# A change to a kernel

A Trainium2 kernel in raw Bass. Each change is traced through the code before it is run; then its result is given, and at the end why.

## The inputs

From the reference program:

~~~python
kernel_name = 'mk_perceiver_d1_seqx_r8_2a6f53'
~~~

The reference program's inputs, by name, type and shape:

~~~text
x: float32 [32, 64, 256]
ctx_2048: float32 [32, 1601, 256]
mask_BxS2_bk0: bool [32, 1601]
L0_attn_in_proj_w: float32 [1344, 256]
L0_attn_conv_w: float32 [768, 1, 4]
L0_attn_conv_b: float32 [768]
L0_attn_dt_bias: float32 [64]
L0_attn_A_log: float32 [64]
L0_attn_D: float32 [64]
L0_attn_norm_w: float32 [512]
L0_attn_out_proj_w: float32 [256, 512]
L0_ffn_gate_weight: float32 [32, 256]
L0_ffn_gate_up_proj: float32 [32, 192, 256]
L0_ffn_down_proj: float32 [32, 256, 96]
~~~

## The kernel

This version passes the check below. Parts that the changes do not touch are left out, as marked.

~~~python
from contextlib import ExitStack
import concourse.bass as bass
from concourse import mybir
F32 = mybir.dt.float32
I32 = mybir.dt.int32
U32 = mybir.dt.uint32
U8 = mybir.dt.uint8
ALU = mybir.AluOpType
ACT = mybir.ActivationFunctionType
AX = mybir.AxisListType
P = 128
D = 256
KD = D // P
B, SEQ, CTX = 32, 64, 1601
TOK = B * SEQ
TILES = TOK // P
TB = P // SEQ
CHUNKS = -(-CTX // P)
LAST = CHUNKS - 1
LAST_ROWS = CTX - LAST * P
INTER, STATE, HEADS, HD, TAPS = 512, 128, 64, 8, 4
CONV = INTER + 2 * STATE
CB = CONV // P
IB = INTER // P
PROJ = INTER + CONV + HEADS
LEVELS = (32, 16, 8, 4, 2, 1)
NL = len(LEVELS)
EXPERTS, TOP, EI, KEEP = 32, 8, 96, 0.8
GE = 4
GROUPS = EXPERTS // GE
GW = GE * EI
HB = GW // P
# ... lines 33 to 39 stand in the diff
        def sem(name):
            return stack.enter_context(nc.semaphore(name))
        fresh = []
        def loop_sem(name):
            fresh.append(sem(name))
            return fresh[-1]
        def start_loop_sems(eng):
            for s in fresh:
                eng.sem_inc(s, 1)
            fresh.clear()
        bank = [stack.enter_context(nc.psum_tensor(f"bank{n}", [P, 512], F32)) for n in range(8)]
        ident = sb("ident", [P, P])
        ones = sb("ones", [P, P])
        level_sum = sb("level_sum", [P, NL, P])
        level_mask = sb("level_mask", [P, NL, P])
        expert_no = sb("expert_no", [P, EXPERTS, TOP])
        minus_half = sb("minus_half", [P, TILES])
        w_in_sb = sb("w_in_sb", [P, KD, PROJ])
        w_out_sb = sb("w_out_sb", [P, IB, D])
        w_router_sb = sb("w_router_sb", [P, KD, EXPERTS])
        conv_w_sb = sb("conv_w_sb", [P, CB, TAPS])
        conv_b_sb = sb("conv_b_sb", [P, CB])
        dt_bias_sb = sb("dt_bias_sb", [P, HEADS])
        neg_a = sb("neg_a", [P, HEADS])
        half_d = sb("half_d", [P, HEADS])
        norm_sb = sb("norm_sb", [P, IB])
        x_all = sb("x_all", [P, TILES, D])
        xt_all = sb("xt_all", [P, TILES, D])
        dt_all = sb("dt_all", [P, TILES, HEADS])
        adt_all = sb("adt_all", [P, TILES, HEADS])
        comb_all = sb("comb_all", [P, TILES, EXPERTS])
        xn = sb("xn", [P, D])
        xt = sb("xt", [P, KD, P])
        stats = sb("stats", [P, 6])
        moments = sb("moments", [P, 2])
        var_eps = sb("var_eps", [P, 1])
        rstd = sb("rstd", [P, 1])
        phase = stack.enter_context(ExitStack())
        def tmp(name, shape, dt=F32):
            return phase.enter_context(nc.sbuf_tensor(name, shape, dt))
        CW = TB * D + TB * (D + 1)
        chunks = tmp("chunks", [P, 2, CHUNKS, CW])
        ctx_t_sb = [[chunks[:, p, c, 0:TB * D].rearrange("p (b k m) -> p b k m", b=TB, k=KD)
                     for c in range(CHUNKS)] for p in range(2)]
        ctx_sb = [[chunks[:, p, c, TB * D:CW].rearrange("p (b d) -> p b d", b=TB)
                   for c in range(CHUNKS)] for p in range(2)]
        mask_u8 = tmp("mask_u8", [P, CHUNKS, B], U8)
# ... lines 87 to 134 stand in the diff
        rows_ready = loop_sem("rows_ready")
# ... lines 136 to 141 stand in the diff
        ln2_stats = loop_sem("ln2_stats")
        ln2_moments = loop_sem("ln2_moments")
        ln2_var = loop_sem("ln2_var")
        ln2_rstd = loop_sem("ln2_rstd")
        ln2_normed = loop_sem("ln2_normed")
        ln2_turned = loop_sem("ln2_turned")
# ... lines 148 to 159 stand in the diff
                start_loop_sems(sp)
# ... lines 161 to 189 stand in the diff
                pool.memset(ones[:], 1.0).then_inc(ones_set, 1)
                pool.memset(minus_half[:], -0.5).then_inc(half_set, 1)
                for p in range(2):
                    for c in range(CHUNKS):
                        last = pool.memset(ctx_sb[p][c][:, :, D:D + 1], 1.0)
                last.then_inc(ones_col, 1)
                pool.wait_ge(half_set, 1)
                pool.wait_ge(ln1_step, 3)
                pool.tensor_tensor(rstd1[:], var1[:], minus_half[:], ALU.pow).then_inc(ln1_rstd, 1)
                with pool.Fori(0, TILES) as t:
                    pool.wait_ge(ln2_var, after(t + 1))
                    pool.tensor_tensor(rstd[:], var_eps[:], minus_half[:, 0:1], ALU.pow).then_inc(ln2_rstd, 1)
                    pool.wait_ge(ln2_ready, after(t + 1))
                    pool.tensor_copy(xt_all[:, t, :], xt[:].rearrange("p k m -> p (k m)")).then_inc(xt_kept, 1)
# ... lines 204 to 218 stand in the diff
                last.then_inc(ln1_step, 1)
                dve.wait_ge(ln1_step, 1)
                for t in range(TILES):
                    last = dve.bn_aggr(moments1[:, t, :], stats1[:, t, :])
                last.then_inc(ln1_step, 1)
# ... lines 224 to 406 stand in the diff
        phase = stack.enter_context(ExitStack())
        step_abs = tmp("step_abs", [P, TILES * HEADS])
        step_exp = tmp("step_exp", [P, TILES * HEADS])
        step_log = tmp("step_log", [P, TILES * HEADS])
        z_abs = sem("z_abs")
        z_exp = sem("z_exp")
        z_log = sem("z_log")
        a_exp = sem("a_exp")
        step_done = sem("step_done")
        gu_loaded = sem("gu_loaded")
        down_loaded = sem("down_loaded")
        dt_flat = dt_all[:].rearrange("p t h -> p (t h)")
        conv = tmp("conv", [P, CB, P])
        conv_tanh = tmp("conv_tanh", [P, CB, P])
        act2 = tmp("act2", [P, CB, P])
        decay = tmp("decay", [P, NL, HEADS])
# ... lines 423 to 425 left out
        own = tmp("own", [P, HEADS])
# ... lines 427 to 434 left out
        y_sum = tmp("y_sum", [P, 1])
# ... lines 436 to 512 left out
        xr_kept = sem("xr_kept")
# ... lines 514 to 516 left out
        with nc.Block() as block:
            @block.sync
            def _(sp):
                start_loop_sems(sp)
        with nc.Block() as block:
            @block.sync
            def _(sp):
                for n, e in enumerate(range(0, EXPERTS, 8)):
                    sp.dma_start(w_gu_sb[:, :, e:e + 8, :],
                                 w_gu.rearrange("(k p) e f -> p k e f", p=P)[:, :, e:e + 8, :]).then_inc(gu_loaded, 16)
                sp.dma_start(w_down_sb[:], w_down.rearrange("(n p) d -> p n d", p=P)).then_inc(down_loaded, 16)
            @block.scalar
            def _(act):
                act.activation(neg_a[:], neg_a[:], ACT.Exp).then_inc(a_exp, 1)
                act.activation(step_abs[:], dt_flat, ACT.Abs).then_inc(z_abs, 1)
                act.wait_ge(z_abs, 1)
# ... lines 533 to 538 stand in the diff
                    act.copy(xs[:].rearrange("p k m -> p (k m)"), xt_all[:, t, :]).then_inc(xs_ready, 1)
                    act.wait_ge(conv_projected, after(t + 1))
                    act.wait_ge(conv_acted, after(t))
                    for m in CONV_ORDER:
                        act.activation(conv[:, m, :], ps_conv_block(m), ACT.Identity, bias=conv_b_sb[:, m:m + 1],
                                       scale=conv_w_sb[:, m, TAPS - 1:TAPS]).then_inc(conv_first, 1)
                    act.wait_ge(decay_summed, after(t + 1))
                    act.activation(decay[:], ps_decay, ACT.Exp).then_inc(decay_ready, 1)
                    act.wait_ge(conv_step, after((t + 1) * (TAPS - 1) * CB))
                    act.activation(conv_tanh[:], conv[:], ACT.Tanh, scale=0.5).then_inc(conv_tanhed, 1)
                    act.wait_ge(gate_projected, after(t + 1))
                    act.activation(gate_tanh[:], ps_gate[:], ACT.Tanh, scale=0.5).then_inc(gate_tanhed, 1)
                    act.wait_ge(y_gated_ready, after(t + 1))
                    act.activation(y_square[:], y_gated[:], ACT.Square, accum_out=y_sum[:]).then_inc(y_summed, 1)
                    act.wait_ge(y_turned, after(t + 1))
                    act.copy(yt[:], ps_yt).then_inc(yt_ready, 1)
                    act.wait_ge(ln3_turned, after(t + 1))
                    act.copy(xr[:], ps_x3).then_inc(xr_ready, 1)
                    act.wait_ge(xr_ready, after(t + 1))
                    waited(act)
                    act.copy(xt_all[:, t, :], xr[:].rearrange("p k m -> p (k m)")).then_inc(xr_kept, 1)
                    act.wait_ge(router_step, after(t * ROUTER_STEPS + 1))
                    act.activation(r_exp[:], ps_logit, ACT.Exp, bias=r_max[:, 0:1], accum_out=r_sum[:]
                                   ).then_inc(r_exped, 1)
            @block.gpsimd
            def _(pool):
                with pool.Fori(0, TILES) as t:
                    pool.wait_ge(decay_ready, after(t + 1))
                    pool.wait_ge(xdt_ready, after(t + 1))
                    for j in range(NL - 1):
                        pool.tensor_tensor(by_head(xdec[:, j, :]), by_head(xdt[:]), spread(decay[:, j, :]),
                                           ALU.mult).then_inc(xdec_ready, 1)
# ... lines 571 to 693 left out
            def _(pe):
                pe.wait_ge(step_done, 6 + IB)
                with pe.Fori(0, TILES) as t:
# ... lines 697 to 699 left out
                    for m in range(CB):
                        for k in range(KD):
                            last = pe.matmul(ps_conv_block(m), w_in_sb[:, k, INTER + m * P:INTER + (m + 1) * P],
# ... lines 703 to 705 left out
                    for k in range(KD):
                        last = pe.matmul(ps_gate[:], xs[:, k, :], w_in_sb[:, k, 0:INTER],
# ... lines 708 to 710 left out
                    for j in range(NL):
                        last = pe.matmul(ps_decay[:, j, :], level_sum[:, j, :], adt_all[:, t, :],
# ... lines 713 to 716 left out
                    for m in range(IB):
                        last = pe.transpose(ps_x[:, m * P:(m + 1) * P], act2[:, m, :], ident[:])
# ... lines 719 to 732 left out
                    for m in range(IB):
                        last = pe.transpose(ps_yt[:, m, :], y_gated[:, m * P:(m + 1) * P], ident[:])
                    last.then_inc(y_turned, 1)
                    pe.wait_ge(yt_ready, after(t + 1))
                    for m in range(IB):
                        last = pe.matmul(ps_mix, yt[:, m, :], w_out_sb[:, m, :], start=(m == 0), stop=(m == IB - 1))
                    last.then_inc(mixed, 1)
                    pe.wait_ge(ln3_normed, after(t + 1))
                    for k in range(KD):
                        last = pe.transpose(ps_x3[:, k, :], xn[:, k * P:(k + 1) * P], ident[:])
                    last.then_inc(ln3_turned, 1)
                    pe.wait_ge(xr_ready, after(t + 1))
                    for k in range(KD):
                        last = pe.matmul(ps_logit, xr[:, k, :], w_router_sb[:, k, :], start=(k == 0), stop=(k == KD - 1))
                    last.then_inc(routed, 1)
# ... lines 748 to 750 left out
        gate = tmp("gate", [P, 2, GW])
# ... lines 752 to 754 left out
        ps_gate_e = [bank[0][:, 0:GW], bank[1][:, 0:GW]]
        ps_up_e = [bank[2][:, 0:GW], bank[3][:, 0:GW]]
        ps_ht = [bank[4][:, 0:GW], bank[5][:, 0:GW]]
        ps_y = bank[6][:, 0:D]
# ... lines 759 to 765 left out
        downed = sem("downed")
        summed = loop_sem("summed")
        added = loop_sem("added")
        stored = sem("stored")
        with nc.Block() as block:
            @block.sync
            def _(sp):
                start_loop_sems(sp)
        with nc.Block() as block:
            @block.sync
            def _(sp):
                out_v = out.rearrange("(t p) d -> t p d", p=P)
                with sp.Fori(0, TILES) as t:
                    sp.wait_ge(added, after(t + 1))
                    sp.dma_start(out_v[t], x_all[:, t, :]).then_inc(stored, 16)
# ... lines 781 to 786 stand in the diff
                    act.copy(xe[:].rearrange("p k m -> p (k m)"), xt_all[:, t, :]).then_inc(xe_ready, 1)
                    for g in range(GROUPS + 1):
                        if g < GROUPS:
                            act.wait_ge(gu_projected, after(t * GROUPS + g + 1))
                            act.activation(gate[:, g % 2, :], ps_gate_e[g % 2], ACT.Silu).then_inc(gate_silued, 1)
                        if g >= 1:
                            act.wait_ge(h_turned, after(t * GROUPS + g))
                            act.copy(ht[:, (g - 1) % 2, :], ps_ht[(g - 1) % 2]).then_inc(ht_ready, 1)
            @block.gpsimd
            def _(pool):
                with pool.Fori(0, TILES) as t:
                    for g in range(GROUPS):
                        pool.wait_ge(up_gated, after(t * GROUPS + g + 1))
                        pool.tensor_tensor(hidden[:, g % 2, :].rearrange("p (e f) -> p e f", e=GE),
                                           up_gate[:, g % 2, :].rearrange("p (e f) -> p e f", e=GE),
                                           comb_all[:, t, g * GE:(g + 1) * GE].unsqueeze(2).broadcast_to([P, GE, EI]),
                                           ALU.mult).then_inc(weighted, 1)
            @block.vector
            def _(dve):
                with dve.Fori(0, TILES) as t:
                    for g in range(GROUPS):
# ... lines 808 to 810 left out
                        dve.tensor_tensor(up_gate[:, g % 2, :], gate[:, g % 2, :], ps_up_e[g % 2], ALU.mult
                                          ).then_inc(up_gated, 1)
                    dve.wait_ge(summed, after(t + 1))
                    dve.tensor_tensor(x_all[:, t, :], ps_y, x_all[:, t, :], ALU.add).then_inc(added, 1)
            @block.tensor
            def _(pe):
                pe.wait_ge(gu_loaded, 64)
                pe.wait_ge(down_loaded, 16)
                with pe.Fori(0, TILES) as t:
                    def project(g):
# ... lines 821 to 824 left out
                        for ps, f in ((ps_gate_e, 0), (ps_up_e, EI)):
                            for k in range(KD):
                                last = pe.matmul(ps[g % 2].rearrange("p (e f) -> p e f", e=GE), xe[:, k, :],
# ... lines 828 to 830 left out
                    def turn(g):
                        pe.wait_ge(weighted, after(t * GROUPS + g + 1))
                        for m in range(HB):
                            last = pe.transpose(ps_ht[g % 2][:, m * P:(m + 1) * P],
                                                hidden[:, g % 2, m * P:(m + 1) * P], ident[:])
                        last.then_inc(h_turned, 1)
                    def down(g):
# ... lines 838 to 840 left out
                        for m in range(HB):
                            last = pe.matmul(ps_y, ht[:, g % 2, m * P:(m + 1) * P], w_down_sb[:, g * HB + m, :],
# ... lines 843 to 851 left out
def after(n):
    return n + 1
# ... lines 854 to 856 left out
def level_constants():
    import numpy as np
    at = np.arange(P)
    total = np.zeros((P, NL, P), np.float32)
    mask = np.zeros((P, NL, P), np.float32)
    for j, half in enumerate(LEVELS):
# ... lines 863 to 867 left out
        after = same & second[None, :] & (k > middle[None, :]) & (k <= tok)
        before = same & ~second[None, :] & (k > tok) & (k <= middle[None, :])
        total[:, j, :] = after | before
        mask[:, j, :] = 0.25 * (same & ~second[:, None] & second[None, :])
    return total, mask
def kernel(x, ctx_2048, mask_BxS2_bk0, L0_attn_in_proj_w, L0_attn_conv_w, L0_attn_conv_b, L0_attn_dt_bias,
           L0_attn_A_log, L0_attn_D, L0_attn_norm_w, L0_attn_out_proj_w, L0_ffn_gate_weight,
           L0_ffn_gate_up_proj, L0_ffn_down_proj):
    import numpy as np
    import concourse.bacc as bacc
    from concourse.bass_utils import run_bass_kernel_spmd
    a = np.asarray
    total, mask = level_constants()
    ctx = a(ctx_2048).reshape(TILES, TB, CTX, D)
    arrays = {
        "x": a(x).reshape(TOK, D),
        "ctx": ctx,
        "ctx_t": ctx.transpose(0, 1, 3, 2),
        "mask_t": a(mask_BxS2_bk0).T,
        "w_in": a(L0_attn_in_proj_w).T,
        "conv_w": a(L0_attn_conv_w).reshape(CONV, TAPS),
        "conv_b": a(L0_attn_conv_b).reshape(CB, P).T,
        "dt_bias": np.broadcast_to(a(L0_attn_dt_bias), (P, HEADS)),
        "a_log": np.broadcast_to(a(L0_attn_A_log), (P, HEADS)),
        "skip_d": np.broadcast_to(a(L0_attn_D), (P, HEADS)),
        "norm_w": a(L0_attn_norm_w).reshape(IB, P).T,
        "w_out": a(L0_attn_out_proj_w).T,
# ... lines 895 to 900 stand in the diff
        "c_expert": np.broadcast_to(np.arange(EXPERTS, dtype=np.float32)[None, :, None], (P, EXPERTS, TOP)),
    }
    arrays = {f"in_{k}": np.ascontiguousarray(v) for k, v in arrays.items()}
    nc = bacc.Bacc("TRN2", target_bir_lowering=False, num_devices=1)
    args = [nc.dram_tensor(k, v.shape, mybir.dt.from_np(v.dtype), kind="ExternalInput").ap()
            for k, v in arrays.items()]
    out = nc.dram_tensor("out_dram", (TOK, D), F32, kind="ExternalOutput").ap()
    build(nc, *args, out)
    r = run_bass_kernel_spmd(nc, [arrays], core_ids=[0])
    return r.results[0]["out_dram"].reshape(B, SEQ, D)
~~~

## The check

Each version is built for the chip and then run in the instruction-level simulator with its race detector on. The run must end, and the outputs must be finite and agree with the reference within bounds. A version can fail by a data race, a semaphore race, a deadlock, NaN or inf, wrong values, a read of memory that it has not written, or a refusal by the build. The simulator fills memory that was never written with NaN and refuses most reads of bytes that still belong to an earlier tile.

## Change 1, to the kernel above

~~~diff
--- before.py
+++ after.py
@@ -33,7 +33,7 @@
 EPS = 1e-5
 MASKED = 1e30
 def build(nc, x, ctx, ctx_t, mask_t, w_in, conv_w, conv_b, dt_bias, a_log, skip_d, norm_w, w_out,
-          w_router, w_gu, w_down, c_ident, c_sum, c_mask, c_expert, out):
+          w_router, w_gu, w_down, c_before, c_ident, c_sum, c_mask, c_expert, out):
     with ExitStack() as stack:
         def sb(name, shape, dt=F32):
             return stack.enter_context(nc.sbuf_tensor(name, shape, dt))
@@ -87,48 +87,59 @@
         mask_f = tmp("mask_f", [P, CHUNKS * B])
         mask_bias = tmp("mask_bias", [P, CHUNKS, B])
         count = tmp("count", [1, CHUNKS * TILES])
-        flags = tmp("flags", [1, CHUNKS * TILES], I32)
+        before_last = tmp("before_last", [1, CHUNKS, TILES])
+        any_active = tmp("any_active", [1, CHUNKS * TILES])
+        first_f = tmp("first_f", [1, TILES])
+        first_chunk = tmp("first_chunk", [1, TILES], I32)
+        n_active = tmp("n_active", [1, TILES], I32)
         stats1 = tmp("stats1", [P, TILES, 6])
         moments1 = tmp("moments1", [P, TILES, 2])
         var1 = tmp("var1", [P, TILES])
         rstd1 = tmp("rstd1", [P, TILES])
+        qn = tmp("qn", [P, D])
+        qt = tmp("qt", [P, KD, P])
         col_max = tmp("col_max", [P, P])
         q_max = tmp("q_max", [P, 1])
         max_diag = tmp("max_diag", [P, P])
         max_rows = tmp("max_rows", [P, P])
-        probs = tmp("probs", [P, CHUNKS, P])
+        masked = [tmp(f"masked{p}", [P, CHUNKS, P]) for p in range(2)]
         valid = tmp("valid", [P, 1])
         denom = tmp("denom", [P, 1])
         weight = tmp("weight", [P, 1])
+        scrap = tmp("scrap", [P, 2])
         ps_qt = bank[0][:, 0:D].rearrange("p (k m) -> p k m", k=KD)
-        ps_xt = bank[0][:, D:2 * D].rearrange("p (k m) -> p k m", k=KD)
+        ps_fence_s = bank[0][:, 510:512]
         ps_s = [bank[1 + c // 4][:, (c % 4) * P:(c % 4 + 1) * P] for c in range(CHUNKS)]
         ps_o = bank[5]
+        ps_fence_o = bank[5][:, 510:512]
         ps_max = bank[6][:, 0:P]
         ps_rows = bank[6][:, P:2 * P]
-        ps_dt = bank[6][:, 2 * P:2 * P + HEADS]
-        ps_fence = bank[5][:, 510:512]
+        ps_xt = bank[7][:, 0:D].rearrange("p (k m) -> p k m", k=KD)
+        ps_dt = bank[7][:, D:D + HEADS]
         ps_count = bank[7][0:1, 0:CHUNKS * B]
         x_loaded = sem("x_loaded")
         mask_cleared = sem("mask_cleared")
         mask_loaded = sem("mask_loaded")
         const_loaded = sem("const_loaded")
+        weights_loaded = sem("weights_loaded")
         ones_set = sem("ones_set")
         half_set = sem("half_set")
-        mask_ready = sem("mask_ready")
+        mask_step = sem("mask_step")
         counted = sem("counted")
-        flags_ready = sem("flags_ready")
+        first_ready = sem("first_ready")
         ln1_step = sem("ln1_step")
         ln1_rstd = sem("ln1_rstd")
         ones_col = sem("ones_col")
         ctx_loaded = [sem("ctx_loaded0"), sem("ctx_loaded1")]
-        gathered = loop_sem("gathered")
+        wait_taken = sem("wait_taken")
         q_normed = loop_sem("q_normed")
         q_turned = loop_sem("q_turned")
         q_ready = loop_sem("q_ready")
         scored = loop_sem("scored")
         max_cleared = loop_sem("max_cleared")
+        chunk_masked = loop_sem("chunk_masked")
         chunk_maxed = loop_sem("chunk_maxed")
+        maxed = loop_sem("maxed")
         max_turned = loop_sem("max_turned")
         q_maxed = loop_sem("q_maxed")
         diag_ready = loop_sem("diag_ready")
@@ -136,6 +147,7 @@
         rows_copied = loop_sem("rows_copied")
         shifted = loop_sem("shifted")
         exped = loop_sem("exped")
+        gathered = loop_sem("gathered")
         denom_ready = loop_sem("denom_ready")
         weight_ready = loop_sem("weight_ready")
         x2_ready = loop_sem("x2_ready")
@@ -148,12 +160,31 @@
         ln2_ready = loop_sem("ln2_ready")
         xt_kept = loop_sem("xt_kept")
         dt_projected = loop_sem("dt_projected")
-        dt_biased = sem("dt_biased")
-        def active(eng, c, t):
-            return eng.value_load(flags[0:1, bass.ds(t + c * TILES, 1)], min_val=0, max_val=1)
-        wait_taken = sem("wait_taken")
+        dt_biased = loop_sem("dt_biased")
         def waited(eng):
             eng.sem_inc(wait_taken, 1)
+        def first_of(eng, t):
+            return eng.value_load(first_chunk[0:1, bass.ds(t, 1)], min_val=0, max_val=LAST)
+        def active_chunks(eng, first, work):
+            work(LAST)
+            def back(c):
+                if c >= 0:
+                    with eng.If(first <= c):
+                        work(c)
+                        back(c - 1)
+            back(LAST - 1)
+        def rows(c):
+            return P if c < LAST else LAST_ROWS
+        def in_step(eng, step, lead=0):
+            for i in range(-lead, 1):
+                step(i, i % 2)
+            with eng.Fori(0, (TILES - 2) // 2) as j:
+                for n in (1, 2):
+                    step(j * 2 + n, n % 2)
+            for i in (TILES - 1, TILES):
+                step(i, i % 2)
+        def exists(i, ahead):
+            return not isinstance(i, int) or 0 <= i + ahead < TILES
         with nc.Block() as block:
             @block.sync
             def _(sp):
@@ -161,29 +192,28 @@
         with nc.Block() as block:
             @block.sync
             def _(sp):
-                sp.dma_start(x_all[:], x.rearrange("(t p) d -> p t d", p=P)).then_inc(x_loaded, 16)
                 sp.wait_ge(mask_cleared, 1)
                 sp.dma_start(mask_u8[:, 0:LAST, :],
                              mask_t[0:LAST * P, :].rearrange("(c p) b -> p c b", p=P)).then_inc(mask_loaded, 16)
                 sp.dma_start(mask_u8[0:LAST_ROWS, LAST, :], mask_t[LAST * P:CTX, :]).then_inc(mask_loaded, 16)
-                sp.wait_ge(flags_ready, 1)
+                sp.wait_ge(first_ready, 1)
                 sp.wait_ge(ones_col, 1)
-                with sp.Fori(0, TILES // 2) as j:
+                def load_tile(t, p):
+                    def load(c):
+                        n = rows(c)
+                        sp.dma_start(ctx_t_sb[p][c][:, :, :, 0:n],
+                                     ctx_t[t].rearrange("b (k p) m -> p b k m", p=P)[:, :, :, c * P:c * P + n]
+                                     ).then_inc(ctx_loaded[p], 16)
+                        sp.dma_start(ctx_sb[p][c][0:n, :, 0:D],
+                                     ctx[t, :, c * P:c * P + n, :].rearrange("b m d -> m b d")
+                                     ).then_inc(ctx_loaded[p], 16)
+                    active_chunks(sp, first_of(sp, t), load)
+                load_tile(0, 0)
+                load_tile(1, 1)
+                with sp.Fori(1, TILES // 2) as j:
                     for p in range(2):
-                        t = j * 2 + p
-                        def load(c):
-                            n = P if c < LAST else LAST_ROWS
-                            sp.dma_start(ctx_t_sb[p][c][:, :, :, 0:n],
-                                         ctx_t[t].rearrange("b (k p) m -> p b k m", p=P)[:, :, :, c * P:c * P + n]
-                                         ).then_inc(ctx_loaded[p], 16)
-                            sp.dma_start(ctx_sb[p][c][0:n, :, 0:D],
-                                         ctx[t, :, c * P:c * P + n, :].rearrange("b m d -> m b d")
-                                         ).then_inc(ctx_loaded[p], 16)
-                        sp.wait_ge(gathered, after(t))
-                        load(LAST)
-                        for c in range(LAST):
-                            with sp.If(active(sp, c, t) > 0):
-                                load(c)
+                        sp.wait_ge(gathered, after(j * 2 + p - 1))
+                        load_tile(j * 2 + p, p)
             @block.gpsimd
             def _(pool):
                 pool.memset(mask_u8[:], 0).then_inc(mask_cleared, 1)
@@ -204,15 +234,25 @@
             @block.vector
             def _(dve):
                 dve.wait_ge(mask_loaded, 32)
-                dve.tensor_copy(mask_f[:], mask_u8[:].rearrange("p c b -> p (c b)")).then_inc(mask_ready, 1)
-                dve.wait_ge(mask_ready, 1)
+                dve.tensor_copy(mask_f[:], mask_u8[:].rearrange("p c b -> p (c b)")).then_inc(mask_step, 1)
+                dve.wait_ge(mask_step, 1)
                 dve.tensor_scalar(mask_bias[:].rearrange("p c b -> p (c b)"), mask_f[:], MASKED, MASKED,
-                                  ALU.mult, ALU.subtract).then_inc(mask_ready, 1)
+                                  ALU.mult, ALU.subtract).then_inc(mask_step, 1)
                 dve.wait_ge(counted, 1)
                 dve.tensor_reduce(count[:], ps_count.rearrange("p (n b) -> p n b", b=TB), AX.X, ALU.add
-                                  ).then_inc(mask_ready, 1)
-                dve.wait_ge(mask_ready, 3)
-                dve.tensor_scalar(flags[:], count[:], 1.0, None, ALU.min).then_inc(flags_ready, 1)
+                                  ).then_inc(mask_step, 1)
+                dve.wait_ge(mask_step, 3)
+                dve.tensor_scalar(any_active[:], count[:], 1.0, None, ALU.min).then_inc(mask_step, 1)
+                dve.wait_ge(mask_step, 4)
+                dve.wait_ge(const_loaded, 32)
+                dve.tensor_tensor(any_active[:], any_active[:], before_last[:].rearrange("p c t -> p (c t)"), ALU.mult
+                                  ).then_inc(mask_step, 1)
+                dve.wait_ge(mask_step, 5)
+                dve.tensor_reduce(first_f[:], any_active[:].rearrange("p (c t) -> p t c", t=TILES), AX.X, ALU.min
+                                  ).then_inc(mask_step, 1)
+                dve.wait_ge(mask_step, 6)
+                dve.tensor_scalar(n_active[:], first_f[:], -1.0, 1.0, ALU.mult, ALU.add)
+                dve.tensor_scalar(first_chunk[:], first_f[:], float(LAST), None, ALU.add).then_inc(first_ready, 1)
                 dve.wait_ge(x_loaded, 16)
                 for t in range(TILES):
                     last = dve.bn_stats(stats1[:, t, :], x_all[:, t, :])
@@ -224,183 +264,194 @@
                 dve.wait_ge(ln1_step, 2)
                 dve.tensor_scalar(var1[:], moments1[:, :, 1], EPS, None, ALU.add).then_inc(ln1_step, 1)
                 dve.wait_ge(ln1_rstd, 1)
-                dve.wait_ge(const_loaded, 13 * 16)
+                dve.wait_ge(weights_loaded, 12 * 16)
                 n_max = dve.alloc_register("dve_chunks_maxed")
-                n_sub = dve.alloc_register("dve_chunks_shifted")
                 dve.reg_mov(n_max, 0)
-                dve.reg_mov(n_sub, 0)
-                total = TILES * CHUNKS
-                with dve.Fori(0, TILES) as t:
-                    dve.wait_ge(q_turned, after(t))
-                    dve.tensor_scalar(xn[:], x_all[:, t, :], moments1[:, t, 0:1], rstd1[:, bass.ds(t, 1)],
+                def norm_queries(t):
+                    if not (isinstance(t, int) and t == 0):
+                        dve.wait_ge(q_turned, after(t))
+                    dve.tensor_scalar(qn[:], x_all[:, t, :], moments1[:, t, 0:1], rstd1[:, bass.ds(t, 1)],
                                       ALU.subtract, ALU.mult).then_inc(q_normed, 1)
-                    dve.memset(col_max[:], -MASKED).then_inc(max_cleared, 1)
-                    dve.wait_ge(max_cleared, after(t + 1))
-                    def take_max(c):
-                        n = P if c < LAST else LAST_ROWS
-                        v = dve.snap(n_max, min_val=0, max_val=total)
-                        dve.wait_ge(chunk_maxed, after(v))
-                        for b in range(TB):
-                            cols = slice(b * SEQ, (b + 1) * SEQ)
-                            last = dve.scalar_tensor_tensor(
-                                out=col_max[0:n, cols], in0=ps_s[c][0:n, cols],
-                                scalar=mask_bias[0:n, c, bass.ds(t * TB + b, 1)], in1=col_max[0:n, cols],
-                                op0=ALU.add, op1=ALU.max)
-                        last.then_inc(chunk_maxed, 1)
-                        dve.reg_add(n_max, n_max, 1)
-                    dve.wait_ge(scored, after(t + 1))
-                    waited(dve)
-                    take_max(LAST)
-                    for c in range(LAST):
-                        with dve.If(active(dve, c, t) > 0):
-                            take_max(c)
-                    dve.wait_ge(max_turned, after(t + 1))
-                    dve.tensor_reduce(q_max[:], ps_max, AX.X, ALU.max).then_inc(q_maxed, 1)
-                    dve.wait_ge(q_maxed, after(t + 1))
-                    dve.tensor_scalar(max_diag[:], ident[:], q_max[:, 0:1], None, ALU.mult).then_inc(diag_ready, 1)
-                    dve.tensor_scalar(valid[:], q_max[:], -0.5 * MASKED, None, ALU.is_gt)
-                    dve.wait_ge(rows_copied, after(t + 1))
-                    def shift(c):
-                        n = P if c < LAST else LAST_ROWS
-                        for b in range(TB):
-                            cols = slice(b * SEQ, (b + 1) * SEQ)
-                            last = dve.scalar_tensor_tensor(
-                                out=probs[0:n, c, cols], in0=ps_s[c][0:n, cols],
-                                scalar=mask_bias[0:n, c, bass.ds(t * TB + b, 1)], in1=max_rows[0:n, cols],
-                                op0=ALU.add, op1=ALU.subtract)
-                        last.then_inc(shifted, 1)
-                    shift(LAST)
-                    for c in range(LAST):
-                        with dve.If(active(dve, c, t) > 0):
-                            shift(c)
-                    dve.wait_ge(gathered, after(t + 2))
-                    dve.reciprocal(denom[:], ps_o[:, D:D + 1]).then_inc(denom_ready, 1)
-                    dve.wait_ge(denom_ready, after(t + 1))
-                    dve.tensor_tensor(weight[:], denom[:], valid[:], ALU.mult).then_inc(weight_ready, 1)
-                    dve.wait_ge(weight_ready, after(t + 1))
-                    dve.scalar_tensor_tensor(out=x_all[:, t, :], in0=ps_o[:, 0:D], scalar=weight[:, 0:1],
-                                             in1=x_all[:, t, :], op0=ALU.mult, op1=ALU.add).then_inc(x2_ready, 1)
-                    dve.wait_ge(x2_ready, after(t + 1))
-                    waited(dve)
-                    dve.bn_stats(stats[:], x_all[:, t, :]).then_inc(ln2_stats, 1)
-                    dve.wait_ge(ln2_stats, after(t + 1))
-                    waited(dve)
-                    dve.bn_aggr(moments[:], stats[:]).then_inc(ln2_moments, 1)
-                    dve.wait_ge(ln2_moments, after(t + 1))
-                    dve.tensor_scalar(var_eps[:], moments[:, 1:2], EPS, None, ALU.add).then_inc(ln2_var, 1)
-                    dve.wait_ge(ln2_rstd, after(t + 1))
-                    dve.tensor_scalar(xn[:], x_all[:, t, :], moments[:, 0:1], rstd[:, 0:1],
-                                      ALU.subtract, ALU.mult).then_inc(ln2_normed, 1)
-                    dve.wait_ge(dt_projected, after(t + 1))
-                    dve.tensor_tensor(dt_all[:, t, :], ps_dt, dt_bias_sb[:], ALU.add).then_inc(dt_biased, 1)
+                def step(i, p):
+                    first = first_of(dve, i) if exists(i, 0) else None
+                    if exists(i, 0):
+                        def take_max(c):
+                            n = rows(c)
+                            v = dve.snap(n_max, min_val=0, max_val=TILES * CHUNKS)
+                            dve.tensor_tensor(
+                                masked[p][0:n, c, :].rearrange("p (b s) -> p b s", b=TB),
+                                ps_s[c][0:n, :].rearrange("p (b s) -> p b s", b=TB),
+                                mask_bias[0:n, c, bass.ds(i * TB, TB)].unsqueeze(2).broadcast_to([n, TB, SEQ]),
+                                ALU.add).then_inc(chunk_masked, 1)
+                            dve.wait_ge(chunk_masked, after(v + 1))
+                            dve.wait_ge(chunk_maxed, after(v))
+                            dve.tensor_tensor(col_max[0:n, :], col_max[0:n, :], masked[p][0:n, c, :], ALU.max
+                                              ).then_inc(chunk_maxed, 1)
+                            dve.reg_add(n_max, n_max, 1)
+                        if exists(i, -1):
+                            dve.wait_ge(max_turned, after(i))
+                        dve.memset(col_max[:], -MASKED).then_inc(max_cleared, 1)
+                        dve.wait_ge(max_cleared, after(i + 1))
+                        dve.wait_ge(scored, after(i + 1))
+                        waited(dve)
+                        active_chunks(dve, first, take_max)
+                        dve.memset(scrap[:, 0:1], 0.0).then_inc(maxed, 1)
+                    if exists(i, -1):
+                        t = i - 1
+                        dve.wait_ge(gathered, after(t + 1))
+                        dve.reciprocal(denom[:], ps_o[:, D:D + 1]).then_inc(denom_ready, 1)
+                        dve.wait_ge(denom_ready, after(t + 1))
+                        dve.tensor_tensor(weight[:], denom[:], valid[:], ALU.mult).then_inc(weight_ready, 1)
+                    if exists(i, 0):
+                        dve.wait_ge(max_turned, after(i + 1))
+                        dve.tensor_reduce(q_max[:], ps_max, AX.X, ALU.max).then_inc(q_maxed, 1)
+                        dve.wait_ge(q_maxed, after(i + 1))
+                        dve.tensor_scalar(max_diag[:], ident[:], q_max[:, 0:1], None, ALU.mult).then_inc(diag_ready, 1)
+                        dve.tensor_scalar(valid[:], q_max[:], -0.5 * MASKED, None, ALU.is_gt)
+                    if exists(i, -1):
+                        t = i - 1
+                        dve.wait_ge(weight_ready, after(t + 1))
+                        dve.scalar_tensor_tensor(out=x_all[:, t, :], in0=ps_o[:, 0:D], scalar=weight[:, 0:1],
+                                                 in1=x_all[:, t, :], op0=ALU.mult, op1=ALU.add).then_inc(x2_ready, 1)
+                        dve.wait_ge(x2_ready, after(t + 1))
+                        waited(dve)
+                        dve.bn_stats(stats[:], x_all[:, t, :]).then_inc(ln2_stats, 1)
+                        dve.wait_ge(ln2_stats, after(t + 1))
+                        waited(dve)
+                        dve.bn_aggr(moments[:], stats[:]).then_inc(ln2_moments, 1)
+                        dve.wait_ge(ln2_moments, after(t + 1))
+                        dve.tensor_scalar(var_eps[:], moments[:, 1:2], EPS, None, ALU.add).then_inc(ln2_var, 1)
+                    if exists(i, 1):
+                        norm_queries(i + 1)
+                    if exists(i, -1):
+                        dve.wait_ge(ln2_rstd, after(t + 1))
+                        dve.tensor_scalar(xn[:], x_all[:, t, :], moments[:, 0:1], rstd[:, 0:1],
+                                          ALU.subtract, ALU.mult).then_inc(ln2_normed, 1)
+                    if exists(i, 0):
+                        def shift(c):
+                            n = rows(c)
+                            dve.tensor_tensor(masked[p][0:n, c, :], masked[p][0:n, c, :], max_rows[0:n, :],
+                                              ALU.subtract)
+                        dve.wait_ge(rows_copied, after(i + 1))
+                        waited(dve)
+                        active_chunks(dve, first, shift)
+                        dve.memset(scrap[:, 0:1], 0.0).then_inc(shifted, 1)
+                    if exists(i, -1):
+                        dve.wait_ge(dt_projected, after(t + 1))
+                        dve.tensor_tensor(dt_all[:, t, :], ps_dt, dt_bias_sb[:], ALU.add).then_inc(dt_biased, 1)
+                in_step(dve, step, lead=1)
             @block.scalar
             def _(act):
+                act.dma_start(x_all[:], x.rearrange("(t p) d -> p t d", p=P)).then_inc(x_loaded, 16)
+                act.dma_start(before_last[:], c_before).then_inc(const_loaded, 16)
                 act.dma_start(ident[:], c_ident).then_inc(const_loaded, 16)
-                act.dma_start(level_sum[:], c_sum).then_inc(const_loaded, 16)
-                act.dma_start(level_mask[:], c_mask).then_inc(const_loaded, 16)
-                act.dma_start(expert_no[:], c_expert).then_inc(const_loaded, 16)
-                act.dma_start(w_in_sb[:], w_in.rearrange("(k p) n -> p k n", p=P)).then_inc(const_loaded, 16)
-                act.dma_start(w_out_sb[:], w_out.rearrange("(k p) n -> p k n", p=P)).then_inc(const_loaded, 16)
-                act.dma_start(w_router_sb[:], w_router.rearrange("(k p) n -> p k n", p=P)).then_inc(const_loaded, 16)
-                act.dma_start(conv_w_sb[:], conv_w.rearrange("(k p) n -> p k n", p=P)).then_inc(const_loaded, 16)
-                act.dma_start(conv_b_sb[:], conv_b).then_inc(const_loaded, 16)
-                act.dma_start(dt_bias_sb[:], dt_bias).then_inc(const_loaded, 16)
-                act.dma_start(neg_a[:], a_log).then_inc(const_loaded, 16)
-                act.dma_start(half_d[:], skip_d).then_inc(const_loaded, 16)
-                act.dma_start(norm_sb[:], norm_w).then_inc(const_loaded, 16)
-                n_exp = act.alloc_register("act_chunks_exped")
-                act.reg_mov(n_exp, 0)
-                total = TILES * CHUNKS
-                act.wait_ge(flags_ready, 1)
-                with act.Fori(0, TILES) as t:
-                    act.wait_ge(q_turned, after(t + 1))
-                    act.wait_ge(xt_kept, after(t))
-                    act.copy(xt[:], ps_qt).then_inc(q_ready, 1)
-                    act.wait_ge(rows_ready, after(t + 1))
-                    act.copy(max_rows[:], ps_rows).then_inc(rows_copied, 1)
-                    def exponent(c):
-                        n = P if c < LAST else LAST_ROWS
-                        v = act.snap(n_exp, min_val=0, max_val=total)
-                        act.wait_ge(shifted, after(v + 1))
-                        act.activation(probs[0:n, c, :], probs[0:n, c, :], ACT.Exp, scale=D ** -0.5
-                                       ).then_inc(exped, 1)
-                        act.reg_add(n_exp, n_exp, 1)
-                    exponent(LAST)
-                    for c in range(LAST):
-                        with act.If(active(act, c, t) > 0):
-                            exponent(c)
-                    act.wait_ge(ln2_turned, after(t + 1))
-                    act.copy(xt[:], ps_xt).then_inc(ln2_ready, 1)
+                act.dma_start(level_sum[:], c_sum).then_inc(weights_loaded, 16)
+                act.dma_start(level_mask[:], c_mask).then_inc(weights_loaded, 16)
+                act.dma_start(expert_no[:], c_expert).then_inc(weights_loaded, 16)
+                act.dma_start(w_in_sb[:], w_in.rearrange("(k p) n -> p k n", p=P)).then_inc(weights_loaded, 16)
+                act.dma_start(w_out_sb[:], w_out.rearrange("(k p) n -> p k n", p=P)).then_inc(weights_loaded, 16)
+                act.dma_start(w_router_sb[:], w_router.rearrange("(k p) n -> p k n", p=P)).then_inc(weights_loaded, 16)
+                act.dma_start(conv_w_sb[:], conv_w.rearrange("(k p) n -> p k n", p=P)).then_inc(weights_loaded, 16)
+                act.dma_start(conv_b_sb[:], conv_b).then_inc(weights_loaded, 16)
+                act.dma_start(dt_bias_sb[:], dt_bias).then_inc(weights_loaded, 16)
+                act.dma_start(neg_a[:], a_log).then_inc(weights_loaded, 16)
+                act.dma_start(half_d[:], skip_d).then_inc(weights_loaded, 16)
+                act.dma_start(norm_sb[:], norm_w).then_inc(weights_loaded, 16)
+                act.wait_ge(ones_set, 1)
+                act.activation(scrap[:, 1:2], ones[:, 0:1], ACT.Exp)
+                act.wait_ge(first_ready, 1)
+                def step(i, p):
+                    if exists(i, 0):
+                        act.wait_ge(rows_ready, after(i + 1))
+                        act.copy(max_rows[:], ps_rows).then_inc(rows_copied, 1)
+                    if exists(i, 1):
+                        act.wait_ge(q_turned, after(i + 2))
+                        act.copy(qt[:], ps_qt).then_inc(q_ready, 1)
+                    if exists(i, -1):
+                        act.wait_ge(ln2_turned, after(i))
+                        if exists(i, -2):
+                            act.wait_ge(xt_kept, after(i - 1))
+                        act.copy(xt[:], ps_xt).then_inc(ln2_ready, 1)
+                    if exists(i, 0):
+                        def exponent(c):
+                            n = rows(c)
+                            act.activation(masked[p][0:n, c, :], masked[p][0:n, c, :], ACT.Exp, scale=D ** -0.5)
+                        first = first_of(act, i)
+                        act.wait_ge(shifted, after(i + 1))
+                        waited(act)
+                        active_chunks(act, first, exponent)
+                        act.activation(scrap[:, 1:2], ones[:, 0:1], ACT.Exp).then_inc(exped, 1)
+                in_step(act, step, lead=1)
             @block.tensor
             def _(pe):
-                pe.wait_ge(mask_ready, 1)
+                pe.wait_ge(mask_step, 1)
                 pe.wait_ge(ones_set, 1)
                 pe.matmul(ps_count, ones[:, 0:1], mask_f[:], start=True, stop=True).then_inc(counted, 1)
-                pe.matmul(ps_fence, ones[:], ones[:, 0:2], start=True, stop=True).then_inc(gathered, 1)
-                pe.wait_ge(const_loaded, 13 * 16)
-                n_s = pe.alloc_register("pe_chunks_scored")
-                n_pv = pe.alloc_register("pe_chunks_summed")
+                pe.wait_ge(const_loaded, 32)
+                pe.wait_ge(weights_loaded, 12 * 16)
                 n_ld = [pe.alloc_register(f"pe_chunks_loaded{p}") for p in range(2)]
-                for r in (n_s, n_pv, *n_ld):
+                for r in n_ld:
                     pe.reg_mov(r, 0)
-                total = TILES * CHUNKS
-                pe.wait_ge(flags_ready, 1)
-                with pe.Fori(0, TILES // 2) as j:
-                    for p in range(2):
-                        t = j * 2 + p
-                        pe.wait_ge(q_normed, after(t + 1))
-                        for k in range(KD):
-                            last = pe.transpose(ps_qt[:, k, :], xn[:, k * P:(k + 1) * P], ident[:])
-                        last.then_inc(q_turned, 1)
-                        pe.reg_add(n_ld[p], n_ld[p], 1)
-                        for c in range(LAST):
-                            f = active(pe, c, t)
-                            pe.reg_add(n_ld[p], n_ld[p], f)
-                        pe.wait_ge(ctx_loaded[p], pe.snap(n_ld[p], min_val=0, max_val=total) * 32)
-                        pe.wait_ge(q_ready, after(t + 1))
-                        def score(c):
-                            n = P if c < LAST else LAST_ROWS
-                            for b in range(TB):
-                                for k in range(KD):
-                                    pe.matmul(ps_s[c][0:n, b * SEQ:(b + 1) * SEQ],
-                                                     ctx_t_sb[p][c][:, b, k, 0:n],
-                                                     xt[:, k, b * SEQ:(b + 1) * SEQ],
-                                                     start=(k == 0), stop=(k == KD - 1))
-                            pe.reg_add(n_s, n_s, 1)
-                        score(LAST)
-                        for c in range(LAST):
-                            with pe.If(active(pe, c, t) > 0):
-                                score(c)
-                        pe.matmul(ps_fence, ones[:], ones[:, 0:2], start=True, stop=True).then_inc(scored, 1)
-                        pe.wait_ge(chunk_maxed, after(pe.snap(n_s, min_val=0, max_val=total)))
+                pe.wait_ge(first_ready, 1)
+                def turn_queries(t):
+                    pe.wait_ge(q_normed, after(t + 1))
+                    for k in range(KD):
+                        last = pe.transpose(ps_qt[:, k, :], qn[:, k * P:(k + 1) * P], ident[:])
+                    last.then_inc(q_turned, 1)
+                def scores(t, p):
+                    def score(c):
+                        n = rows(c)
+                        for b in range(TB):
+                            for k in range(KD):
+                                pe.matmul(ps_s[c][0:n, b * SEQ:(b + 1) * SEQ], ctx_t_sb[p][c][:, b, k, 0:n],
+                                          qt[:, k, b * SEQ:(b + 1) * SEQ], start=(k == 0), stop=(k == KD - 1))
+                    first = first_of(pe, t)
+                    pe.reg_add(n_ld[p], n_ld[p],
+                               pe.value_load(n_active[0:1, bass.ds(t, 1)], min_val=1, max_val=CHUNKS))
+                    pe.wait_ge(ctx_loaded[p], pe.snap(n_ld[p], min_val=1, max_val=TILES * CHUNKS) * 32)
+                    pe.wait_ge(q_ready, after(t + 1))
+                    active_chunks(pe, first, score)
+                    pe.matmul(ps_fence_s, ones[:], ones[:, 0:2], start=True, stop=True).then_inc(scored, 1)
+                def step(i, p):
+                    t = i - 1
+                    if exists(i, 0):
+                        pe.wait_ge(maxed, after(i + 1))
                         pe.transpose(ps_max, col_max[:], ident[:]).then_inc(max_turned, 1)
-                        pe.wait_ge(diag_ready, after(t + 1))
+                        pe.wait_ge(diag_ready, after(i + 1))
                         pe.matmul(ps_rows, ones[:], max_diag[:], start=True, stop=True).then_inc(rows_ready, 1)
-                        def gather(c):
-                            n = P if c < LAST else LAST_ROWS
-                            v = pe.snap(n_pv, min_val=0, max_val=total)
-                            pe.wait_ge(exped, after(v + 1))
-                            for b in range(TB):
-                                last = pe.matmul(ps_o[b * SEQ:(b + 1) * SEQ, 0:D + 1],
-                                                 probs[0:n, c, b * SEQ:(b + 1) * SEQ],
-                                                 ctx_sb[p][c][0:n, b, :], start=(c == LAST), stop=(c == LAST),
-                                                 skip_group_check=True)
-                            pe.reg_add(n_pv, n_pv, 1)
-                            return last
-                        gather(LAST)
-                        for c in range(LAST):
-                            with pe.If(active(pe, c, t) > 0):
-                                gather(c)
-                        pe.matmul(ps_fence, ones[:], ones[:, 0:2], start=True, stop=True).then_inc(gathered, 1)
+                    if exists(i, 1):
+                        turn_queries(i + 1)
+                    if exists(i, -1):
                         pe.wait_ge(ln2_normed, after(t + 1))
+                        if exists(i, -2):
+                            pe.wait_ge(dt_biased, after(t))
                         for k in range(KD):
                             last = pe.transpose(ps_xt[:, k, :], xn[:, k * P:(k + 1) * P], ident[:])
                         last.then_inc(ln2_turned, 1)
+                    if exists(i, 1):
+                        scores(i + 1, 1 - p)
+                    if exists(i, -1):
                         pe.wait_ge(ln2_ready, after(t + 1))
                         for k in range(KD):
                             last = pe.matmul(ps_dt, xt[:, k, :], w_in_sb[:, k, PROJ - HEADS:PROJ],
                                              start=(k == 0), stop=(k == KD - 1))
                         last.then_inc(dt_projected, 1)
+                    if exists(i, 0):
+                        def gather(c):
+                            n = rows(c)
+                            for b in range(TB):
+                                pe.matmul(ps_o[b * SEQ:(b + 1) * SEQ, 0:D + 1],
+                                          masked[p][0:n, c, b * SEQ:(b + 1) * SEQ],
+                                          ctx_sb[p][c][0:n, b, :], start=(c == LAST), stop=(c == LAST),
+                                          skip_group_check=True)
+                        first = first_of(pe, i)
+                        pe.wait_ge(exped, after(i + 1))
+                        if exists(i, -1):
+                            pe.wait_ge(x2_ready, after(i))
+                        waited(pe)
+                        active_chunks(pe, first, gather)
+                        pe.matmul(ps_fence_o, ones[:], ones[:, 0:2], start=True, stop=True).then_inc(gathered, 1)
+                in_step(pe, step, lead=1)
         phase.close()
         w_gu_sb = sb("w_gu_sb", [P, KD, EXPERTS, 2 * EI])
         w_down_sb = sb("w_down_sb", [P, GROUPS * HB, D])
@@ -533,6 +584,7 @@
                 act.activation(step_exp[:], step_abs[:], ACT.Exp, scale=-1.0).then_inc(z_exp, 1)
                 act.wait_ge(z_exp, 1)
                 act.activation(step_log[:], step_exp[:], ACT.Ln, bias=1.0).then_inc(z_log, 1)
+                act.activation(y_sum[:], ones[:, 0:1], ACT.Exp)
                 with act.Fori(0, TILES) as t:
                     act.wait_ge(gate_projected, after(t))
                     waited(act)
@@ -781,6 +833,7 @@
                 sp.wait_ge(stored, TILES * 16)
             @block.scalar
             def _(act):
+                act.activation(gate[:, 0, 0:1], ones[:, 0:1], ACT.Silu)
                 with act.Fori(0, TILES) as t:
                     act.wait_ge(gu_projected, after(t * GROUPS))
                     waited(act)
@@ -895,6 +948,7 @@
         "w_router": a(L0_ffn_gate_weight).T,
         "w_gu": a(L0_ffn_gate_up_proj).transpose(2, 0, 1),
         "w_down": a(L0_ffn_down_proj).transpose(0, 2, 1).reshape(EXPERTS * EI, D),
+        "c_before": np.broadcast_to(np.arange(-LAST, 1, dtype=np.float32)[None, :, None], (1, CHUNKS, TILES)),
         "c_ident": np.eye(P, dtype=np.float32),
         "c_sum": total,
         "c_mask": mask,
~~~

### Trace

1. Hunks in order.
   - Signature: adds `c_before`.
   - Buffers: `probs` becomes `masked[0..1]`. `qn`, `qt`, `scrap`, `before_last`, `any_active`, `first_f`, `first_chunk` and `n_active` are new.
   - PSUM: `ps_xt` and `ps_dt` move to bank 7. Fences go to bank 0 and bank 5.
   - Semaphores: `weights_loaded`, `mask_step`, `first_ready`, `chunk_masked` and `maxed` appear; `dt_biased` becomes a loop semaphore.
   - Helpers: `first_of`, `active_chunks`, `rows`, `in_step`, `exists`.
   - Sync: `x_all` load leaves; two tiles are loaded ahead.
   - Vector: first-chunk arithmetic and a skewed loop.
   - Scalar: split constant loads, skewed loop.
   - Tensor: skewed loop.
   - Later blocks: warm-up activations into `y_sum` and `gate`.
   - Host: the `c_before` array.

2. Constants. CTX = 1601 gives CHUNKS = 13, LAST = 12, LAST_ROWS = 65, TILES = 16. `c_before` is (1, 13, 16), matches `before_last`, and stands before `c_ident` both in the dict and in the signature. Rough space per partition: persistent about 69,400 B, `chunks` 106,704 B, other temporaries about 24,000 B. That is near 200,100 B against about 208 KiB usable (212,992 B), so there are some 12 KiB to spare.

3. First-chunk arithmetic. `count` index is c*16+t, because 32 columns per chunk in pairs give 16. `any_active` is 0 or 1, multiplied by c-12; the minimum over c gives first-12, or 0. Then `first_chunk` = first and `n_active` = 13-first. With first = 3 the loader issues chunks 12, 11, ..., 3: ten chunks, and `n_active` is 10. Inactive middle chunks are now loaded too; their bias -1e30 makes Exp zero whenever a row has any valid key. A fully masked query gets exp(0) = 1 and `valid` = 0, which is finite.

4. Are these values ordered for readers? `n_active` has no increment, but `first_chunk` follows it on the in-order Vector queue and carries `first_ready`. Sync, Scalar and Tensor wait for it. Vector reads `first_chunk` itself with no `first_ready` wait; however it has waited on `ln1_step`, raised by later Vector instructions, so the write is complete. `const_loaded` has exactly two loads (32), and counting the others gives 12 for `weights_loaded`: each wait is for the full total.

5. The index schedule. `in_step` gives i = -1, 0, then j = 0..6 with n = 1, 2 giving 1..14, then 15, 16. Parity: -1 % 2 = 1, and `scores(0, 1-p)` uses slot 0; i = 14 scores tile 15 with slot 1. Inside the loop `exists` is always true; is i = 1 with `exists(i, -2)` unsafe? Scalar waits `xt_kept` at `after(0)` = 1, and Tensor waits `dt_biased` at 1. Both are loop semaphores seeded with 1, so these pass at once.

6. Context slots. Tiles 0 and 1 load freely. At t = 2 Sync waits `gathered` >= `after(1)` = 2: seed plus tile 0. The old priming fence that raised `gathered` is gone and the formula now fits its absence. At t = 15 the wait is 15, tiles 0..13. Each chunk adds 32 to `ctx_loaded[p]`; Tensor waits for `n_ld[p]` * 32, cumulative. No later load on that slot starts before Tensor has consumed it.

7. Vector registers and counters. In `take_max`, v = 0: `chunk_masked` >= 2 after one increment, `chunk_maxed` >= 1 by the seed. v = 9 in a middle chunk: 11 and 10, which the sequence supplies. `max_cleared` is waited before the first maximum. Operands start at partition 0, and only one input is in PSUM; the Trainium skill's PSUM page allows a Vector instruction at most one tensor input from PSUM.

8. Can `masked[p]` be overwritten early? Tile i+2 writes it in step i+2; Vector's step i+1 has waited `gathered` at `after(i+1)`, that is, tile i. Scalar's Exp waits `shifted`, raised after all subtractions; Tensor's gather waits `exped`. `max_rows` for tile i+1 is copied after `rows_ready`, which needs `diag_ready` of i+1, and Vector issues that after the shifts of tile i. Closed.

9. `valid` is rewritten in step i while tile i-1's weight needs the old value. The weight multiply stands earlier on the queue, and the wait on `q_maxed` covers a later Vector instruction. The new `valid` serves step i+1's multiply. Closed by order.

10. PSUM, bank by bank.
    - Bank 0: `ps_qt` is copied by Scalar; the next Tensor access there is `ps_fence_s`, after `pe.wait_ge(q_ready, after(t + 1))`.
    - Banks 1-4: `scores(i+1)` stands behind `pe.wait_ge(maxed, after(i + 1))`, and shifting no longer reads `ps_s`.
    - Bank 5: gather i waits `x2_ready` at `after(i)`, so Vector has finished `ps_o` of i-1. At i = 1 the value is 2, one real increment. The LAST chunk's start opens each half in its own quadrants; the fence comes last.
    - Bank 6: `ps_rows` follows `diag_ready`; the next `ps_max` follows `exped`, which comes after Scalar's row copy.
    - Bank 7: is Vector still reading `ps_dt` when `ps_xt` is rewritten? `pe.wait_ge(dt_biased, after(t))` covers tile t-1. `ps_dt` is written after `ln2_ready`. `ps_count` is long read, by `first_ready`.

    The Trainium skill's PSUM page says matmuls complete in program order, so a fence's increment covers the earlier ones.

11. Single buffers. `qn` of i+1 waits `q_turned` at `after(i+1)`. `qt` is rewritten after `q_turned` of i+1, whose transposes follow `scores(i)` on Tensor. `xt` waits `xt_kept` of tile i-2, and the earlier `ps_dt` matmuls precede `ln2_turned`. `xn` was last read before the `dt_projected` that Vector awaited in the previous step. `rstd` and `var_eps` alternate through `ln2_var` and `ln2_rstd`.

12. Could the skew deadlock? Middle step i = 5:
    - Vector maxes tile 5, scored by Tensor in step 4, then needs `gathered` of tile 4, also Tensor's step 4. That needs Scalar's Exp of step 4 and Vector's shift of step 4, all past.
    - Tensor 5 turns the maximum; Vector makes the diagonal, updates tile 4, norms tile 6. Tensor turns tile 6, then waits `ln2_normed` of tile 4, which needs only gpsimd.
    - Scalar copies rows, `qt`, `xt`, then awaits `shifted`, which Vector reaches before its `dt_projected` wait.
    - `scores(6)` needs loads gated on tile 4's gather: done.

    No cycle. At i = 16 only the tile 15 tail runs on three engines, each with its partner. At i = -1 only norm, turn, copy and scores run.

13. Warm-ups. `scrap` column 0 belongs to Vector and column 1 to Scalar; `ones` is awaited by `act.wait_ge(ones_set, 1)`. `y_sum` and `gate[:, 0, 0:1]` are written on Scalar before its own later full writes, and readers wait for those later increments. The builder's register handling in nested `If` is not visible; the printed use of `snap` keeps its former form.

14. Forecast: nothing found fails. The riskiest new access is the bank 7 transpose into `ps_xt` beside Vector's read of `ps_dt`, closed by `pe.wait_ge(dt_biased, after(t))` with the seeded semaphore. The remaining doubt is builder handling of the deeply nested conditions. The version should pass.

Verdict before the run: it passes the check (chance of passing: 84 in 100).

### Result

The version passed the check.

## Why change 1 passed

A near version failed with a semaphore race:

~~~text
SemaphoreRace: PE (I-2546) waits for semaphore $104 weights_loaded >= 176, which can be met by Activation (I-2177) (incremented it to 16), Activation (I-2178) (incremented it to 32), Activation (I-2179) (incremented it to 48), Activation (I-2180) (incremented it to 64), Activation (I-2181) (incremented it to 80), Activation (I-2182) (incremented it to 96), Activation (I-2183) (incremented it to 112), Activation (I-2184) (incremented it to 128), Activation (I-2185) (incremented it to 144), Activation (I-2186) (incremented it to 160), Activation (I-2187) (incremented it to 176) and also by Activation (I-2178) (incremented it to 32), Activation (I-2179) (incremented it to 48), Activation (I-218 [cut]
~~~

From that version to this one:

~~~diff
--- before.py
+++ after.py
@@ -92,4 +92,5 @@
         first_f = tmp("first_f", [1, TILES])
         first_chunk = tmp("first_chunk", [1, TILES], I32)
+        n_active = tmp("n_active", [1, TILES], I32)
         stats1 = tmp("stats1", [P, TILES, 6])
         moments1 = tmp("moments1", [P, TILES, 2])
@@ -251,4 +252,5 @@
                                   ).then_inc(mask_step, 1)
                 dve.wait_ge(mask_step, 6)
+                dve.tensor_scalar(n_active[:], first_f[:], -1.0, 1.0, ALU.mult, ALU.add)
                 dve.tensor_scalar(first_chunk[:], first_f[:], float(LAST), None, ALU.add).then_inc(first_ready, 1)
                 dve.wait_ge(x_loaded, 16)
@@ -263,5 +265,5 @@
                 dve.tensor_scalar(var1[:], moments1[:, :, 1], EPS, None, ALU.add).then_inc(ln1_step, 1)
                 dve.wait_ge(ln1_rstd, 1)
-                dve.wait_ge(weights_loaded, 11 * 16)
+                dve.wait_ge(weights_loaded, 12 * 16)
                 n_max = dve.alloc_register("dve_chunks_maxed")
                 dve.reg_mov(n_max, 0)
@@ -387,5 +389,5 @@
                 pe.matmul(ps_count, ones[:, 0:1], mask_f[:], start=True, stop=True).then_inc(counted, 1)
                 pe.wait_ge(const_loaded, 32)
-                pe.wait_ge(weights_loaded, 11 * 16)
+                pe.wait_ge(weights_loaded, 12 * 16)
                 n_ld = [pe.alloc_register(f"pe_chunks_loaded{p}") for p in range(2)]
                 for r in n_ld:
@@ -405,5 +407,6 @@
                                           qt[:, k, b * SEQ:(b + 1) * SEQ], start=(k == 0), stop=(k == KD - 1))
                     first = first_of(pe, t)
-                    pe.reg_add(n_ld[p], n_ld[p], CHUNKS - first)
+                    pe.reg_add(n_ld[p], n_ld[p],
+                               pe.value_load(n_active[0:1, bass.ds(t, 1)], min_val=1, max_val=CHUNKS))
                     pe.wait_ge(ctx_loaded[p], pe.snap(n_ld[p], min_val=1, max_val=TILES * CHUNKS) * 32)
                     pe.wait_ge(q_ready, after(t + 1))
~~~

The easiest place to break is the split of the constant loads. Scalar used to raise `const_loaded` thirteen times, and the readers waited for `13 * 16`. Now `before_last` and `ident` raise `const_loaded`, and the readers wait for 32. The twelve loads from `level_sum` to `norm_sb` raise `weights_loaded`, and Vector and Tensor wait for `12 * 16` = 192. Only all twelve full increments reach 192, so the wait has one meaning.

The near version waited for `11 * 16`. Its message says that PE waits for `weights_loaded >= 176`, which I-2177 to I-2187 can meet, and also a set that begins at I-2178. Eleven of twelve loads suffice, so any one, `w_in_sb` for example, could still be missing. The printed part names PE's wait; Vector's wait has the same count.

The message reports that different sets of increments can meet the wait; this races because the increment left out is ordered neither after the wait nor after the increments counted. The Trainium skill's DMA page agrees: completion is not FIFO per issuing engine, and only the full count shows that all data landed. A chip run of the near version is not run.

The other main risk, bank 7 shared by `ps_xt` and `ps_dt`, is held by `pe.wait_ge(dt_biased, after(t))`; a version without it is not run.

The trace in hindsight. The forecast was right. Step 4 decided it: it counted two loads on `const_loaded`, twelve on `weights_loaded`, and "each wait is for the full total". Recounting gives 32 and 192. Step 13 is false in "the printed use of `snap` keeps its former form": for `n_ld` on Tensor, `min_val=0` became `min_val=1`. The sums of step 2 and the semaphore values of steps 5 to 7, 10 and 11 recount correctly. Step 14 ranked bank 7 as riskiest. Step 13 left the builder's register handling in nested conditions as not visible; the pass settles that doubt for the builder and simulator only.

To carry over. When a change splits one load semaphore into several, count the loads that raise each one and require every wait on several unordered DMAs to ask for the full total.
